# A change to a kernel

A Trainium2 kernel in raw Bass. Each change is traced through the code before it is run; then its result is given, and at the end why.

## The inputs

The reference program's inputs, by name, type and shape:

~~~text
L0_attn_x: float32 [1, 2048, 512]
L0_attn_w0: float32 [4, 128, 128]
L0_attn_w1: float32 [4, 128, 128]
L0_attn_w2: float32 [4, 128, 128]
L0_attn_W_qkv: float32 [512, 1536]
L0_attn_W_lr: float32 [512, 12]
L0_attn_b_lr: float32 [12]
L0_attn_W_proj: float32 [512, 512]
L0_attn_onorm_w: float32 [128]
L0_ffn_gate_weight: float32 [8, 512]
L0_ffn_gate_lora_A: float32 [16, 512]
L0_ffn_gate_lora_B: float32 [8, 16]
L0_ffn_gate_up_proj: float32 [8, 512, 512]
L0_ffn_down_proj: float32 [8, 256, 512]
L0_ffn_gup_lora_A: float32 [8, 16, 512]
L0_ffn_gup_lora_B: float32 [8, 512, 16]
L0_ffn_down_lora_A: float32 [8, 16, 256]
L0_ffn_down_lora_B: float32 [8, 512, 16]
L0_c: float32 [1, 512]
L0_wmod: float32 [512, 3072]
~~~

## The kernel

This version passes the check below. Parts that the changes do not touch are left out, as marked.

~~~python
from contextlib import ExitStack
import numpy as np
import concourse.bass as bass
from concourse import mybir
F32 = mybir.dt.float32
BF16 = mybir.dt.bfloat16
U32 = mybir.dt.uint32
ALU = mybir.AluOpType
ACT = mybir.ActivationFunctionType
AX = mybir.AxisListType.X
NC = 16
H = 4
NE = 8
NB = 2 * NC + NE
LNEPS = 1e-5
NSA, NSB, NSC = 3.4375, -4.78125, 2.03125
LRBASE = float(np.log(np.expm1(0.01)))
class Engine:
    def __init__(self, sem):
        self.sem, self.queue, self.count = sem, [], 0
    def play(self, eng):
        seen = {}
        for waits, issue, inc in self.queue:
            for sem, value in waits:
                if seen.get(id(sem), 0) < value:
                    eng.wait_ge(sem, value)
                    seen[id(sem)] = value
            ins = issue(eng)
            if inc is not None:
                ins.then_inc(*inc)
def adaln_block(nc, A, out, h2_dram, y_dram):
    ctx = ExitStack()
    with ctx:
        def sb(name, shape, dt=F32):
            return ctx.enter_context(nc.sbuf_tensor("t_" + name, shape, dt))
        def sem(name):
            return ctx.enter_context(nc.semaphore(name))
        PE, DVE, SCA, POOL, SP = [Engine(sem("e_" + n)) for n in ("pe", "dve", "act", "pool", "sp")]
        def op(e, issue, *after):
            e.count += 1
            e.queue.append(([w for w in after if w is not None], issue, (e.sem, 1)))
            return (e.sem, e.count)
        dsems = {}
        def dma(e, name, dst, src, *after, how=None):
            if name not in dsems:
                dsems[name] = [sem("d_" + name), 0]
            s = dsems[name]
            waits = [w for w in after if w is not None]
            if s[1]:
                waits.append((s[0], s[1]))
            s[1] += 16
            e.queue.append((waits, how or (lambda g: g.dma_start(dst, src)), (s[0], 16)))
            return (s[0], s[1])
        wqkv = sb("wqkv", [128, 4, 1536])
# ... lines 55 to 57 left out
        ident = sb("ident", [128, 128])
        identb = sb("identb", [128, 128], BF16)
        ones = sb("ones", [128, 128])
        half = sb("half", [128, 16])
        mhalf = sb("mhalf", [128, 16])
        wlr = sb("wlr", [128, 4, 12])
# ... lines 64 to 68 left out
        wn = sb("wn", [128, 3, H])
# ... lines 70 to 80 left out
        logits, top8, idf = [sb(n, [128, NC, NE]) for n in ("logits", "top8", "idf")]
        idx8 = sb("idx8", [128, NC, NE], U32)
        rmax = sb("rmax", [128, NC])[:, :]
        W = [sb(f"W{i}", [128, 512]) for i in range(3)]
        WT = [sb(f"WT{i}", [128, 512]) for i in range(3)]
        NT = 27648
        arena = sb("arena", [128, NT])
        small = sb("small", [128, 288])
        banks = [ctx.enter_context(nc.psum_tensor(f"bank{i}", [128, 512], F32)) for i in range(8)]
        block = ctx.enter_context(nc.Block())
        pos = [0]
        def at(n):
            o = pos[0]
            pos[0] += n
            assert pos[0] <= NT, pos[0]
            return arena[:, o:o + n]
        spos = [0]
        def sm(n):
            o = spos[0]
            spos[0] += n
            assert spos[0] <= 288
            return small[:, o:o + n]
        def h4(ap):
            return ap.rearrange("p (h d) -> p h d", h=H)
        def bc(ap, n=128):
            return ap.unsqueeze(2).to_broadcast([ap.shape[0], ap.shape[1], n])
        free = [(i, None) for i in range(8)]
        def take():
            i, t = free.pop(0)
            return i, banks[i], t
        def give(i, t):
            free.append((i, t))
        def products(dst, pairs, after, start=True, stop=True):
            def issue(g):
                for n, (o, l, r) in enumerate(pairs):
                    m = g.matmul(o, l, r, start=True, stop=True)
                return m
            return op(PE, issue, *after)
        def heads(bank, lhs, rhs, *after):
            c = [slice(128 * h, 128 * h + 128) for h in range(H)]
            return products(bank, [(bank[:, s], lhs[:, s], rhs[:, s]) for s in c], after)
        def summed(dst, pairs, *after):
            def issue(g):
                for n, (l, r) in enumerate(pairs):
                    m = g.matmul(dst, l, r, start=(n == 0), stop=(n == len(pairs) - 1))
                return m
            return op(PE, issue, *after)
        def turned(bank, src, n, idn, *after):
            def issue(g):
                for k in range(n):
                    m = g.transpose(bank[:, 128 * k:128 * k + 128], src[:, 128 * k:128 * k + 128], idn)
                return m
            return op(PE, issue, *after)
        def act(dst, src, f, *after, scale=1.0, bias=0.0):
            return op(SCA, lambda g: g.activation(dst, src, f, scale=scale, bias=bias), *after)
        def acopy(dst, src, *after):
            return op(SCA, lambda g: g.copy(dst, src), *after)
        def tt(e, dst, a, b, o, *after):
            return op(e, lambda g: g.tensor_tensor(dst, a, b, o), *after)
        def ts(e, dst, a, s1, s2, o0, o1, *after):
            return op(e, lambda g: g.tensor_scalar(dst, a, s1, s2, o0, o1) if s2 is not None
                      else g.tensor_scalar(dst, a, s1, None, o0), *after)
        def stt(dst, a, s, b, o0, o1, *after):
            return op(DVE, lambda g: g.scalar_tensor_tensor(out=dst, in0=a, scalar=s, in1=b, op0=o0, op1=o1), *after)
        def rsum(dst, src, *after):
            return op(DVE, lambda g: g.tensor_reduce(dst, src, AX, ALU.add), *after)
        def recip(dst, src, *after):
            return op(DVE, lambda g: g.reciprocal(dst, src), *after)
        t_m0 = op(POOL, lambda g: g.memset(ident[:, :], 0.0))
# ... lines 150 to 154 left out
        t_up = op(POOL, lambda g: g.affine_select(out=upper[:, :], in_=upper[:, :], compare_op=ALU.is_gt, fill=0.0,
                                                  base=0, pattern=[[1, 128]], channel_multiplier=-1), t_up)
        def counted(dst, n, step, mul, before=None):
            t = op(POOL, lambda g: g.iota(iti[:, 0:n], pattern=[[step, n]], base=0, channel_multiplier=mul), before)
            return op(DVE, lambda g: g.tensor_copy(dst, iti[:, 0:n]), t)
# ... lines 160 to 165 left out
        t_idb = op(DVE, lambda g: g.tensor_copy(identb[:, :], ident[:, :]), t_id)
# ... lines 167 to 173 left out
        ORDER = [1, 0, 2, 4, 3, 5]
        d_wm = {}
        def wmod_load(i):
            d_wm[i] = dma(SP, f"wm{i}", wm[i].rearrange("p (k n) -> p k n", k=4), wmod_v[:, :, 512 * i:512 * i + 512])
# ... lines 178 to 186 left out
        d_lr = dma(SCA, "wlr", wlr[:, :, :], A["W_lr"].rearrange("(k p) n -> p k n", p=128))
# ... lines 188 to 206 left out
        def mod_row(i):
            b, bank, fr = take()
            v = wm[i].rearrange("p (k n) -> p k n", k=4)
            t = summed(bank[:, :], [(cbc[:, 128 * k:128 * k + 128], v[:, k, :]) for k in range(4)], t_cb, d_wm[i], fr)
            return b, bank, t
        b, bank, t = mod_row(1)
        t_ca = ts(DVE, ca_b[:, :], bank[:, :], 1.0, None, ALU.add, None, t)
        give(b, t_ca)
        b, bank, t = mod_row(0)
        t_sa = acopy(sa_b[:, :], bank[:, :], t)
        give(b, t_sa)
        sq3 = [at(512) for _ in range(3)]
        nrm = [sm(4) for _ in range(3)]
        t_W, t_WT = [None] * 3, [None] * 3
# ... lines 221 to 230 left out
        hT = [at(512) for _ in range(2)]
        th = [at(512) for _ in range(2)]
        raw = [at(512) for _ in range(3)]
        sqp = at(1024)
        kl0, kl2, vl, qT, kT, vT = [[at(512) for _ in range(2)] for _ in range(6)]
# ... lines 236 to 238 left out
        tg, hb, sg2, hid, dgt, npp, dgb, dhm = Bf
        def bfa():
            return at(256).bitcast(BF16)
        NX, NXT, NA, NTT, NZ, NZT = [[bfa() for _ in range(3)] for _ in range(6)]
        XH, NAB = [[bfa() for _ in range(3)] for _ in range(2)]
        ap_t, ap_a, ap_s = [at(512) for _ in range(3)]
        assert pos[0] <= base + 6 * 2048 + 512
        pos[0] = after_mod
        osb, oT, h2, h2T = [at(512) for _ in range(4)]
        bst = sm(6)
        mv, rstd = [sm(2) for _ in range(2)], [sm(1) for _ in range(2)]
        z12, na12, e12, p12, s12, lr12 = [sm(12) for _ in range(5)] + [[sm(12) for _ in range(2)]]
        q12 = sm(12)
        n8, r8 = sm(8), sm(8)
        nss, nsr = [[sm(4) for _ in range(3)] for _ in range(2)]
        nb0, nb1, nb2 = [[sm(2).bitcast(BF16) for _ in range(3)] for _ in range(3)]
        wss, wsc = [[sm(4) for _ in range(3)] for _ in range(2)]
        oss, orr = sm(4), sm(4)
        mv2, bst2, rst2 = sm(2), sm(6), sm(1)
        R = {}
        def rd(name):
            return R.get(name)
        def prep(c):
            b2 = c % 2
            t = op(DVE, lambda g: g.bn_stats(bst, x1[:, c, :]), d_x[c])
            t = op(DVE, lambda g: g.bn_aggr(mv[b2], bst), t)
            t = ts(DVE, rstd[b2], mv[b2][:, 1:2], LNEPS, None, ALU.add, None, t)
            t = tt(POOL, rstd[b2], rstd[b2], mhalf[:, 0:1], ALU.pow, t, t_mhalf)
            yield
            yield
            t = ts(DVE, hA, x1[:, c, :], mv[b2][:, 0:1], rstd[b2], ALU.subtract, ALU.mult, t, rd("hA"))
            t = tt(POOL, hA, hA, ca_b[:, :], ALU.mult, t, t_ca)
            t_h = tt(POOL, hA, hA, sa_b[:, :], ALU.add, t, t_sa)
            for _ in range(4):
                yield
# ... lines 274 to 276 left out
            t_hT = acopy(hT[b2], bank[:, :], t, rd(("hT", b2)))
            give(b, t_hT)
            yield
            yield
            hk = [hT[b2][:, 128 * k:128 * k + 128] for k in range(4)]
            t_raw = {}
            L = {}
            lr = rates(hk, t_hT, lr12[b2], L, b2)
            pending = []
            for j in (1, 0, 2):
                b, bank, fr = take()
                for k in range(4):
                    t = product(bank[:, :], hk[k], wqkv[:, k, 512 * j:512 * j + 512], k, 4, t_hT, fr, *d_wq)
                    next(lr, None)
                    if k == 1 and pending:
                        pending.pop()()
                    yield
                ta = act(th[j % 2 or j // 2], bank[:, :], ACT.Tanh, t, rd(("th", j % 2 or j // 2)), scale=0.5)
                def silu(j=j, ta=ta, b=b, bank=bank):
                    t = stt(raw[j], th[j % 2 or j // 2], 1.0, bank[:, :], ALU.add, ALU.mult, ta, rd(("raw", j)))
                    R["th", j % 2 or j // 2] = t
                    give(b, t)
                    t_raw[j] = t
                    if j != 2:
                        R["sq", j] = tt(POOL, sqp[:, 512 * j:512 * j + 512], raw[j], raw[j], ALU.mult, t)
                pending.append(silu)
                next(lr, None)
                yield
            pending.pop()()
            R["hT", b2] = t
            for _ in lr:
                yield
            t = rsum(n8, sqp.rearrange("p (h d) -> p h d", h=8), R["sq", 0], R["sq", 1])
            t = tt(POOL, n8, n8, half[:, 0:8], ALU.pow, t)
            out_t = {}
            b, bank, fr = take()
            tv = turned(bank, raw[2], 4, ident[:, :], t_raw[2], fr)
            out_t["vT"] = acopy(vT[b2], bank[:, :], tv, rd(("vT", b2)))
            give(b, out_t["vT"])
            out_t["vl"] = tt(POOL, h4(vl[b2]), h4(raw[2]), bc(L["r"][:, 4:8]), ALU.mult, L["t"], t_raw[2], rd(("vl", b2)))
            R["raw", 2] = tv
            yield
            yield
            t = ts(DVE, n8, n8, 2e-5, None, ALU.add, None, t)
# ... lines 321 to 327 left out
            for name, n, dst, ts_ in (("kT", 1, kT, tk), ("qT", 0, qT, tq)):
# ... lines 329 to 335 left out
            tb = tt(POOL, h4(kl2[b2]), h4(raw[1]), bc(L["r"][:, 8:12]), ALU.mult, L["t"], tk, rd(("kl2", b2)))
            tc = tt(POOL, h4(kl0[b2]), h4(raw[1]), bc(L["r"][:, 0:4]), ALU.mult, L["t"], tk, rd(("kl0", b2)))
            out_t["kl2"], out_t["kl0"] = tb, tc
            PREP[c] = out_t
        def rates(hk, t_hT, dst, res, b2):
            b, bank, fr = take()
            for k in range(4):
                t = product(bank[:, 0:12], hk[k], wlr[:, k, :], k, 4, t_hT, fr, d_lr)
            t = tt(DVE, z12, bank[:, 0:12], blr[:, :], ALU.add, t, t_blr)
            give(b, t)
            yield
            t = stt(na12, z12, -1.0, z12, ALU.mult, ALU.min, t)
            te = act(e12, na12, ACT.Exp, t)
            yield
            yield
            t = ts(DVE, s12, e12, 2.0, None, ALU.add, None, te)
            yield
            t = recip(s12, s12, t)
            yield
            t = tt(DVE, s12, s12, e12, ALU.mult, t)
            yield
            t = tt(DVE, q12, s12, s12, ALU.mult, t)
            yield
            t = ts(DVE, p12, q12, 1.0 / 15, None, ALU.mult, None, t)
            yield
            for n in (13, 11, 9, 7, 5, 3):
                t = stt(p12, p12, 1.0 / n, q12, ALU.add, ALU.mult, t)
                yield
            t = stt(p12, p12, 1.0, s12, ALU.add, ALU.mult, t)
            t2 = ts(DVE, z12, z12, 0.0, None, ALU.max, None, t)
            yield
            res["r"], res["t"] = dst, stt(dst, p12, 2.0, z12, ALU.mult, ALU.add, t2)
        def product(dst, l, r, k, n, *after):
            return op(PE, lambda g: g.matmul(dst, l, r, start=(k == 0), stop=(k == n - 1)), *after)
        PREP = {}
        def ttt(c):
            P, b2 = PREP[c], c % 2
            b, gbank, fr = take()
            t_g = heads(gbank, kT[b2], W[0], P["kT"], t_W[0], fr)
            bh_, hbank, fr = take()
            t_hb = heads(hbank, kT[b2], W[2], t_W[2], fr)
            R["kT", b2] = t_hb
# ... lines 378 to 380 left out
            t_tg = act(tg, gbank[:, :], ACT.Tanh, t_g, scale=0.5)
            t_hbs = acopy(hb, hbank[:, :], t_hb)
            give(bh_, t_hbs)
            t_sg = stt(sg2, tg, 1.0, gbank[:, :], ALU.add, ALU.mult, t_tg)
            give(b, t_sg)
            t_hid = tt(POOL, hid, sg2, hb, ALU.mult, t_sg, t_hbs)
            t_dhm = tt(DVE, dhm, dbank[:, :], sg2, ALU.mult, t_d, t_sg)
            yield
            t_dg = tt(DVE, dgt, dbank[:, :], hb, ALU.mult, t_hbs)
            give(bd, t_dg)
            src = {1: (hid, vl[b2], t_hid, P["vl"], 4e-7), 2: (kl2[b2], dhm, P["kl2"], t_dhm, 4e-7)}
            order = (2, 1, 0)
            t_x, t_r, t_xt, t_a, t_t, t_z, t_n = [{} for _ in range(7)]
            def gradient(i):
                l, r, w1_, w2_, eps = src[i]
                b, bank, fr = take()
                t = heads(bank, l, r, w1_, w2_, fr)
                R[{1: ("vl", b2), 2: ("kl2", b2), 0: ("kl0", b2)}[i]] = t
                t_x[i] = acopy(XH[i], bank[:, :], t)
                give(b, t_x[i])
            def squares(i):
                t = tt(POOL, sq3[i], XH[i], XH[i], ALU.mult, t_x[i])
                t_r[i] = rsum(nss[i], h4(sq3[i]), t)
            def norm_sum(i):
                b, bank, fr = take()
                t = summed(bank[:, 0:4], [(ones[:, :], nss[i])], t_r[i], fr)
                t = op(DVE, lambda g: g.tensor_copy(nb0[i], bank[:, 0:4]), t)
                give(b, t)
                t_n[i] = tt(POOL, nb1[i], nb0[i], half[:, 0:4], ALU.pow, t)
            def normed(i):
                t = ts(DVE, nb2[i], nb1[i], src[i][4], None, ALU.add, None, t_n[i])
                t = recip(nsr[i], nb2[i], t)
                t_x[i] = tt(DVE, h4(NX[i]), h4(XH[i]), bc(nsr[i]), ALU.mult, t)
            def transposed(i):
                b, bank, fr = take()
                bb = bank[:, 0:256].bitcast(BF16)
                t = turned(bb, NX[i], 4, identb[:, :], t_x[i], t_idb, fr)
                t_xt[i] = acopy(NXT[i], bb, t)
                give(b, t_xt[i])
            gradient(2)
# ... lines 421 to 423 left out
            gradient(1)
            yield
            t_dgb = stt(dgb, npp, 2.0, dgt, ALU.add, ALU.mult, t, t_dg)
            src[0] = (kl0[b2], dgb, P["kl0"], t_dgb, 8e-7)
            yield
            squares(2)
            gradient(0)
            yield
            squares(1)
            norm_sum(2)
            yield
            squares(0)
            norm_sum(1)
            yield
            normed(2)
            transposed(2)
            yield
            norm_sum(0)
            normed(1)
            transposed(1)
            yield
            def gram(i, it):
                b, bank, fr = take()
                t = heads(bank, NXT[i], NXT[i], t_xt[i], fr)
                t_a[i] = acopy(NA[i], bank[:, :], t)
                give(b, t_a[i])
                last = (NX, NXT)[it]
                t_z[i] = ts(DVE, NZ[i], last[i], NSA, None, ALU.mult, None, (t_x, t_xt)[it][i])
            def poly(i):
                b, bank, fr = take()
                t = heads(bank, NA[i], NA[i], t_a[i], fr)
                t_t[i] = acopy(NTT[i], bank[:, :], t)
                give(b, t_t[i])
                ta = ts(DVE, NAB[i], NA[i], NSB, None, ALU.mult, None, t_a[i])
                tb = ts(DVE, NTT[i], NTT[i], NSC, None, ALU.mult, None, t_t[i])
                t_t[i] = tt(DVE, NTT[i], NTT[i], NAB[i], ALU.add, tb, ta)
            def step(i, it):
                b, bank, fr = take()
                l, r = (NTT[i], NX[i]) if it == 0 else (NX[i], NTT[i])
                t = heads(bank, l, r, t_t[i], fr)
                t = acopy(NZT[i], bank[:, :], t)
                give(b, t)
                t_x[i] = tt(DVE, NX[i] if it == 0 else sq3[i], NZT[i], NZ[i], ALU.add, t, t_z[i])
            def added(i):
                t = tt(DVE, WT[i][:, :], sq3[i], WT[i][:, :], ALU.add, t_x[i], t_WT[i])
                t = act(sq3[i], WT[i][:, :], ACT.Square, t)
                t = rsum(wss[i], h4(sq3[i]), t)
                t_n[i] = tt(POOL, wss[i], wss[i], half[:, 0:4], ALU.pow, t)
            gram(2, 0)
            yield
            gram(1, 0)
            yield
            normed(0)
            poly(2)
            transposed(0)
            yield
            poly(1)
            yield
            gram(0, 0)
            step(2, 0)
            yield
            transposed(2)
            step(1, 0)
            yield
            poly(0)
            transposed(1)
            yield
            gram(2, 1)
            step(0, 0)
            yield
            gram(1, 1)
            transposed(0)
            yield
            poly(2)
            yield
            poly(1)
            gram(0, 1)
            yield
            step(2, 1)
            yield
            poly(0)
            step(1, 1)
            yield
            added(2)
            step(0, 1)
            yield
            added(1)
            yield
            added(0)
            yield
            for i in order:
                t = ts(DVE, wss[i], wss[i], 1e-5, None, ALU.add, None, t_n[i])
                t = recip(wsc[i], wss[i], t)
                t = tt(DVE, wsc[i], wsc[i], wn[:, i, :], ALU.mult, t, t_wn)
                t_WT[i] = tt(DVE, h4(WT[i][:, :]), h4(WT[i][:, :]), bc(wsc[i]), ALU.mult, t)
                b, bank, fr = take()
                t = turned(bank, WT[i], 4, ident[:, :], t_WT[i], fr)
                t_W[i] = acopy(W[i][:, :], bank[:, :], t, rd(("W", i)))
                give(b, t_W[i])
                yield
        def apply_(c):
# ... lines 525 to 528 left out
            ta = act(ap_t, bank[:, :], ACT.Tanh, tg_, scale=0.5)
# ... lines 530 to 537 left out
            t = tt(DVE, ap_s, ap_a, hbank[:, :], ALU.mult, th_, t)
# ... lines 539 to 543 left out
            t_o = acopy(osb, bank[:, :], t)
            t = act(ap_t, bank[:, :], ACT.Square, t)
            give(b, t)
            yield
            yield
            yield
            t = rsum(oss, h4(ap_t), t)
# ... lines 551 to 553 left out
            yield
            yield
            t = tt(DVE, h4(osb), h4(osb), bc(orr), ALU.mult, t)
# ... lines 557 to 559 left out
            t = acopy(oT, bank[:, :], t)
            give(b, t)
            yield
# ... lines 563 to 567 left out
            t_x1 = tt(DVE, x1[:, c, :], x1[:, c, :], bank[:, :], ALU.add, t)
# ... lines 569 to 573 left out
            t = ts(DVE, rst2, mv2[:, 1:2], LNEPS, None, ALU.add, None, t)
            t = tt(POOL, rst2, rst2, mhalf[:, 0:1], ALU.pow, t)
            yield
            yield
            t = ts(DVE, h2, x1[:, c, :], mv2[:, 0:1], rst2, ALU.subtract, ALU.mult, t, rd("h2s"), rd("h2"))
            t = tt(POOL, h2, h2, cb_b[:, :], ALU.mult, t, t_cbm)
            t = tt(POOL, h2, h2, sb_b[:, :], ALU.add, t, t_sbm)
            R["h2s"] = dma(SP, "h2s", h2_dram[128 * c:128 * c + 128, :], h2, t)
            yield
            yield
            yield
# ... lines 585 to 588 left out
            t_h2 = acopy(h2T, bank[:, :], t, rd("h2T"))
            give(b, t_h2)
            yield
# ... lines 592 to 596 left out
            tl = op(DVE, lambda g: g.tensor_copy(logits[:, c, :], bank[:, 0:NE]), t)
            give(b, tl)
            R["logits"] = tl
        def choose():
            every = lambda ap: ap.to_broadcast([128, NC, NE])
            t = op(DVE, lambda g: g.tensor_reduce(rmax, logits[:, :, :], AX, ALU.max), R["logits"])
            t = tt(DVE, logits[:, :, :], logits[:, :, :], bc(rmax, NE), ALU.subtract, t)
            t = act(logits[:, :, :], logits[:, :, :], ACT.Exp, t)
            for c in range(NC):
                t1 = op(DVE, lambda g, c=c: g.max(top8[:, c, :], logits[:, c, :]), t)
            for c in range(NC):
                t2 = op(DVE, lambda g, c=c: g.max_index(idx8[:, c, :], top8[:, c, :], logits[:, c, :]), t1)
            t2 = op(DVE, lambda g: g.tensor_copy(idf[:, :, :], idx8[:, :, :]), t2)
            both = [oh[0][:, :, :], oh[1][:, :, :]]
            for k in range(2):
                t3 = tt(DVE, both[k], every(iota8[:, :].unsqueeze(1)), every(idf[:, :, k:k + 1]), ALU.is_equal, t2, t_io)
            t4 = tt(DVE, rmax.unsqueeze(2), top8[:, :, 0:1], top8[:, :, 1:2], ALU.add, t1)
            t4 = recip(rmax, rmax, t4)
            for k in range(2):
                t4 = tt(DVE, wk[:, k, :].unsqueeze(2), top8[:, :, k:k + 1], rmax.unsqueeze(2), ALU.mult, t4)
            return t3, t4
# ... lines 618 to 674 left out
        for _ in prep(0):
            pass
        for row, dst in ((4, cb_b), (3, sb_b)):
# ... lines 678 to 686 left out
        def gate_row(row, dst, factor):
            b, bank, t = mod_row(row)
            t1 = ts(DVE, dst, bank[:, :], 0.0, 2.0, ALU.is_ge, ALU.mult, t)
            t2 = ts(DVE, tmpg, bank[:, :], -1.0, None, ALU.mult, None, t1)
            t2 = tt(DVE, tmpg, bank[:, :], tmpg, ALU.max, t2)
            give(b, t2)
            t2 = ts(DVE, tmpg, tmpg, 0.25, factor, ALU.max, ALU.mult, t2)
            return stt(dst, dst, -1.0, tmpg, ALU.add, ALU.mult, t2)
# ... lines 695 to 703 left out
        def all_of(*gs):
            for g in gs:
                yield from g
        HOPS_A, HOPS_P, SLOTS = 32, 46, 28
        for c in range(NC + 1):
            fills = []
            if c >= 1:
                fills.append([apply_(c - 1), HOPS_A, 0])
            if c + 1 < NC:
                fills.append([prep(c + 1), HOPS_P, 0])
            if c < NC:
                for n, _ in enumerate(ttt(c)):
                    for f in fills:
                        while f[2] < f[1] * (n + 1) / SLOTS:
                            next(f[0], None)
                            f[2] += 1
            while fills:
                fills = [f for f in fills if next(f[0], f) is not f]
# ... lines 722 to 730 left out
        def piece(n):
            cut[0] += n
            return scr[:, cut[0] - n:cut[0]]
# ... lines 734 to 744 left out
        RING = 8
# ... lines 746 to 760 left out
        def gather(b):
            r = b % RING
            d_g[b] = dma(POOL, f"g{r}", None, None, *(endp if b < RING else [R["xg", r]]), t_slot,
                         how=lambda g: g.indirect_dma_start(
                             out=xg[r], out_offset=None, in_=h2_dram,
                             in_offset=bass.IndirectOffsetOnAxis(ap=slot_tok[:, b:b + 1], axis=0)))
# ... lines 767 to 793 left out
        def block_expert(b):
            def issue(g):
                which[b] = g.value_load(ebu[0:1, b:b + 1], min_val=0, max_val=NE - 1)
            PE.queue.append(([t_eb], issue, None))
        st = {}
        def block_turn(b):
            bb, bank, fr = take()
            t = turned(bank, xg[b % RING], 4, ident[:, :], d_g[b], fr)
            R["xg", b % RING] = t
            if b + RING < NB:
                gather(b + RING)
            t = acopy(xT[b % 2], bank[:, :], t, rd(("xT", b % 2)))
            give(bb, t)
            st["xT", b] = t
# ... lines 808 to 811 left out
            def issue(g):
                for k in range(4):
                    m = g.matmul(bank[:, :], xT[u][:, 128 * k:128 * k + 128],
                                 gup_e[:, bass.ds(which[b], 1), 512 * k:512 * k + 512], start=(k == 0), stop=(k == 3))
                return m
# ... lines 817 to 824 left out
        def block_down(b):
            u = b % 2
            bb, bank, fr = take()
            t = turned(bank, fs[u], 2, ident[:, :], st["fs", b], fr)
            R["fs", u] = t
            t = acopy(fT[u], bank[:, 0:256], t, rd(("fT", u)))
            give(bb, t)
            st["fT", b] = t
# ... lines 833 to 835 left out
            def issue(g):
                for k in range(2):
                    m = g.matmul(bank[:, :], fT[u][:, 128 * k:128 * k + 128],
                                 dwn_e[:, bass.ds(which[b], 1), 512 * k:512 * k + 512], start=(k == 0), stop=(k == 1))
                return m
# ... lines 841 to 873 left out
        def _(g):
            PE.play(g)
        @block.vector
        def _(g):
            DVE.play(g)
        @block.scalar
        def _(g):
            SCA.play(g)
        @block.gpsimd
        def _(g):
            POOL.play(g)
        @block.sync
        def _(g):
            SP.play(g)
def kernel(**inputs):
# ... lines 889 to 906 left out
    arrays, A = {}, {}
    for name, v in a.items():
        v = _np.ascontiguousarray(v)
        arrays["in_" + name] = v
        A[name] = nc.dram_tensor("in_" + name, v.shape, _mybir.dt.from_np(v.dtype), kind="ExternalInput").ap()
    out = nc.dram_tensor("out_x", (2048, 512), _mybir.dt.float32, kind="ExternalOutput").ap()
    h2d = nc.dram_tensor("h2_scratch", (2048, 512), _mybir.dt.float32, kind="Internal").ap()
    yd = nc.dram_tensor("y_scratch", (128 * NB, 512), _mybir.dt.float32, kind="Internal").ap()
# ... lines 915 to 918 left out
~~~

## The check

Each version is built for the chip and then run in the instruction-level simulator with its race detector on. The run must end, and the outputs must be finite and agree with the reference within bounds. A version can fail by a data race, a semaphore race, a deadlock, NaN or inf, wrong values, a read of memory that it has not written, or a refusal by the build. The simulator fills memory that was never written with NaN and refuses most reads of bytes that still belong to an earlier tile.

## Change 1, to the kernel above

~~~diff
--- before.py
+++ after.py
@@ -14,6 +14,8 @@
 NB = 2 * NC + NE
 LNEPS = 1e-5
 NSA, NSB, NSC = 3.4375, -4.78125, 2.03125
+TURNS = ("S" * 3 + "A" * 3 + "S" * 12 + "2" * 4 + "1" * 4 + "0" * 4 + ("P" + "L" * 0) * 7 + "L"
+         + "2210P1A0PL" * 3 + "210210210APL" * 30)
 LRBASE = float(np.log(np.expm1(0.01)))
 class Engine:
     def __init__(self, sem):
@@ -255,69 +257,65 @@
         wss, wsc = [[sm(4) for _ in range(3)] for _ in range(2)]
         oss, orr = sm(4), sm(4)
         mv2, bst2, rst2 = sm(2), sm(6), sm(1)
+        def spread(works, turns):
+            running = {}
+            for name in turns:
+                if name in works:
+                    if name not in running:
+                        running[name] = works[name]()
+                    yield next(running[name], None)
+            for name in works:
+                yield from running.get(name) or works[name]()
         R = {}
         def rd(name):
             return R.get(name)
         def prep(c):
             b2 = c % 2
             t = op(DVE, lambda g: g.bn_stats(bst, x1[:, c, :]), d_x[c])
+            yield
             t = op(DVE, lambda g: g.bn_aggr(mv[b2], bst), t)
+            yield
             t = ts(DVE, rstd[b2], mv[b2][:, 1:2], LNEPS, None, ALU.add, None, t)
             t = tt(POOL, rstd[b2], rstd[b2], mhalf[:, 0:1], ALU.pow, t, t_mhalf)
             yield
-            yield
             t = ts(DVE, hA, x1[:, c, :], mv[b2][:, 0:1], rstd[b2], ALU.subtract, ALU.mult, t, rd("hA"))
+            yield
             t = tt(POOL, hA, hA, ca_b[:, :], ALU.mult, t, t_ca)
+            yield
             t_h = tt(POOL, hA, hA, sa_b[:, :], ALU.add, t, t_sa)
-            for _ in range(4):
-                yield
+            yield
             b, bank, fr = take()
             t = turned(bank, hA, 4, ident[:, :], t_h, fr)
             R["hA"] = t
             t_hT = acopy(hT[b2], bank[:, :], t, rd(("hT", b2)))
             give(b, t_hT)
-            yield
+            HK[c] = t_hT
             yield
             hk = [hT[b2][:, 128 * k:128 * k + 128] for k in range(4)]
             t_raw = {}
-            L = {}
-            lr = rates(hk, t_hT, lr12[b2], L, b2)
-            pending = []
             for j in (1, 0, 2):
                 b, bank, fr = take()
                 for k in range(4):
                     t = product(bank[:, :], hk[k], wqkv[:, k, 512 * j:512 * j + 512], k, 4, t_hT, fr, *d_wq)
-                    next(lr, None)
-                    if k == 1 and pending:
-                        pending.pop()()
                     yield
-                ta = act(th[j % 2 or j // 2], bank[:, :], ACT.Tanh, t, rd(("th", j % 2 or j // 2)), scale=0.5)
-                def silu(j=j, ta=ta, b=b, bank=bank):
-                    t = stt(raw[j], th[j % 2 or j // 2], 1.0, bank[:, :], ALU.add, ALU.mult, ta, rd(("raw", j)))
-                    R["th", j % 2 or j // 2] = t
-                    give(b, t)
-                    t_raw[j] = t
-                    if j != 2:
-                        R["sq", j] = tt(POOL, sqp[:, 512 * j:512 * j + 512], raw[j], raw[j], ALU.mult, t)
-                pending.append(silu)
-                next(lr, None)
-                yield
-            pending.pop()()
+                n = j % 2 or j // 2
+                ta = act(th[n], bank[:, :], ACT.Tanh, t, rd(("th", n)), scale=0.5)
+                yield
+                t_raw[j] = stt(raw[j], th[n], 1.0, bank[:, :], ALU.add, ALU.mult, ta, rd(("raw", j)))
+                R["th", n] = t_raw[j]
+                give(b, t_raw[j])
+                yield
+                if j != 2:
+                    R["sq", j] = tt(POOL, sqp[:, 512 * j:512 * j + 512], raw[j], raw[j], ALU.mult, t_raw[j])
+                    yield
+                if j == 0:
+                    tn = rsum(n8, sqp.rearrange("p (h d) -> p h d", h=8), R["sq", 0], R["sq", 1])
+                    yield
+                    tn = tt(POOL, n8, n8, half[:, 0:8], ALU.pow, tn)
+                    yield
             R["hT", b2] = t
-            for _ in lr:
-                yield
-            t = rsum(n8, sqp.rearrange("p (h d) -> p h d", h=8), R["sq", 0], R["sq", 1])
-            t = tt(POOL, n8, n8, half[:, 0:8], ALU.pow, t)
             out_t = {}
-            b, bank, fr = take()
-            tv = turned(bank, raw[2], 4, ident[:, :], t_raw[2], fr)
-            out_t["vT"] = acopy(vT[b2], bank[:, :], tv, rd(("vT", b2)))
-            give(b, out_t["vT"])
-            out_t["vl"] = tt(POOL, h4(vl[b2]), h4(raw[2]), bc(L["r"][:, 4:8]), ALU.mult, L["t"], t_raw[2], rd(("vl", b2)))
-            R["raw", 2] = tv
-            yield
-            yield
-            t = ts(DVE, n8, n8, 2e-5, None, ALU.add, None, t)
+            t = ts(DVE, n8, n8, 2e-5, None, ALU.add, None, tn)
             yield
             t = recip(r8, n8, t)
             yield
@@ -325,7 +323,7 @@
             yield
             tq = tt(DVE, h4(raw[0]), h4(raw[0]), bc(r8[:, 0:4]), ALU.mult, t)
             yield
-            for name, n, dst, ts_ in (("kT", 1, kT, tk), ("qT", 0, qT, tq)):
+            for name, n, dst, ts_ in (("kT", 1, kT, tk), ("vT", 2, vT, t_raw[2]), ("qT", 0, qT, tq)):
                 b, bank, fr = take()
                 t = turned(bank, raw[n], 4, ident[:, :], ts_, fr)
                 R["raw", n] = t
@@ -333,21 +331,25 @@
                 give(b, ta)
                 out_t[name] = ta
                 yield
-            tb = tt(POOL, h4(kl2[b2]), h4(raw[1]), bc(L["r"][:, 8:12]), ALU.mult, L["t"], tk, rd(("kl2", b2)))
-            tc = tt(POOL, h4(kl0[b2]), h4(raw[1]), bc(L["r"][:, 0:4]), ALU.mult, L["t"], tk, rd(("kl0", b2)))
-            out_t["kl2"], out_t["kl0"] = tb, tc
+            lr, t_lr = RATES[c]
+            out_t["vl"] = tt(POOL, h4(vl[b2]), h4(raw[2]), bc(lr[:, 4:8]), ALU.mult, t_lr, t_raw[2], rd(("vl", b2)))
+            yield
+            out_t["kl2"] = tt(POOL, h4(kl2[b2]), h4(raw[1]), bc(lr[:, 8:12]), ALU.mult, t_lr, tk, rd(("kl2", b2)))
+            yield
+            out_t["kl0"] = tt(POOL, h4(kl0[b2]), h4(raw[1]), bc(lr[:, 0:4]), ALU.mult, t_lr, tk, rd(("kl0", b2)))
+            R["k in raw"], R["v in raw"] = out_t["kl0"], out_t["vl"]
             PREP[c] = out_t
-        def rates(hk, t_hT, dst, res, b2):
-            b, bank, fr = take()
-            for k in range(4):
-                t = product(bank[:, 0:12], hk[k], wlr[:, k, :], k, 4, t_hT, fr, d_lr)
+        def rates(c):
+            b, bank, fr = take()
+            t = summed(bank[:, 0:12], [(hT[c % 2][:, 128 * k:128 * k + 128], wlr[:, k, :]) for k in range(4)],
+                       HK[c], fr, d_lr)
+            R["hT of rates"] = t
             t = tt(DVE, z12, bank[:, 0:12], blr[:, :], ALU.add, t, t_blr)
             give(b, t)
             yield
             t = stt(na12, z12, -1.0, z12, ALU.mult, ALU.min, t)
             te = act(e12, na12, ACT.Exp, t)
             yield
-            yield
             t = ts(DVE, s12, e12, 2.0, None, ALU.add, None, te)
             yield
             t = recip(s12, s12, t)
@@ -364,169 +366,139 @@
             t = stt(p12, p12, 1.0, s12, ALU.add, ALU.mult, t)
             t2 = ts(DVE, z12, z12, 0.0, None, ALU.max, None, t)
             yield
-            res["r"], res["t"] = dst, stt(dst, p12, 2.0, z12, ALU.mult, ALU.add, t2)
+            RATES[c] = lr12[c % 2], stt(lr12[c % 2], p12, 2.0, z12, ALU.mult, ALU.add, t2)
         def product(dst, l, r, k, n, *after):
             return op(PE, lambda g: g.matmul(dst, l, r, start=(k == 0), stop=(k == n - 1)), *after)
-        PREP = {}
-        def ttt(c):
+        PREP, RATES, HK, GRAD = {}, {}, {}, {}
+        def start(c):
             P, b2 = PREP[c], c % 2
-            b, gbank, fr = take()
-            t_g = heads(gbank, kT[b2], W[0], P["kT"], t_W[0], fr)
             bh_, hbank, fr = take()
-            t_hb = heads(hbank, kT[b2], W[2], t_W[2], fr)
-            R["kT", b2] = t_hb
+            t_hb = heads(hbank, kT[b2], W[2], P["kT"], t_W[2], fr)
+            yield
+            t_hbs = acopy(hb, hbank[:, :], t_hb)
+            give(bh_, t_hbs)
+            yield
             bd, dbank, fr = take()
             t_d = heads(dbank, vT[b2], WT[1], P["vT"], t_WT[1], fr)
             R["vT", b2] = t_d
+            yield
+            b, gbank, fr = take()
+            t_g = heads(gbank, kT[b2], W[0], t_W[0], fr)
+            R["kT", b2] = t_g
+            yield
             t_tg = act(tg, gbank[:, :], ACT.Tanh, t_g, scale=0.5)
-            t_hbs = acopy(hb, hbank[:, :], t_hb)
-            give(bh_, t_hbs)
+            yield
+            t_dg = tt(DVE, dgt, dbank[:, :], hb, ALU.mult, t_hbs, t_d)
+            yield
             t_sg = stt(sg2, tg, 1.0, gbank[:, :], ALU.add, ALU.mult, t_tg)
             give(b, t_sg)
+            yield
+            t_dhm = tt(DVE, dhm, dbank[:, :], sg2, ALU.mult, t_d, t_sg)
+            give(bd, t_dhm)
+            GRAD[2] = (kl2[b2], dhm, P["kl2"], t_dhm, 4e-7)
+            yield
             t_hid = tt(POOL, hid, sg2, hb, ALU.mult, t_sg, t_hbs)
-            t_dhm = tt(DVE, dhm, dbank[:, :], sg2, ALU.mult, t_d, t_sg)
-            yield
-            t_dg = tt(DVE, dgt, dbank[:, :], hb, ALU.mult, t_hbs)
-            give(bd, t_dg)
-            src = {1: (hid, vl[b2], t_hid, P["vl"], 4e-7), 2: (kl2[b2], dhm, P["kl2"], t_dhm, 4e-7)}
-            order = (2, 1, 0)
-            t_x, t_r, t_xt, t_a, t_t, t_z, t_n = [{} for _ in range(7)]
-            def gradient(i):
-                l, r, w1_, w2_, eps = src[i]
-                b, bank, fr = take()
-                t = heads(bank, l, r, w1_, w2_, fr)
-                R[{1: ("vl", b2), 2: ("kl2", b2), 0: ("kl0", b2)}[i]] = t
-                t_x[i] = acopy(XH[i], bank[:, :], t)
-                give(b, t_x[i])
-            def squares(i):
-                t = tt(POOL, sq3[i], XH[i], XH[i], ALU.mult, t_x[i])
-                t_r[i] = rsum(nss[i], h4(sq3[i]), t)
-            def norm_sum(i):
-                b, bank, fr = take()
-                t = summed(bank[:, 0:4], [(ones[:, :], nss[i])], t_r[i], fr)
-                t = op(DVE, lambda g: g.tensor_copy(nb0[i], bank[:, 0:4]), t)
-                give(b, t)
-                t_n[i] = tt(POOL, nb1[i], nb0[i], half[:, 0:4], ALU.pow, t)
-            def normed(i):
-                t = ts(DVE, nb2[i], nb1[i], src[i][4], None, ALU.add, None, t_n[i])
-                t = recip(nsr[i], nb2[i], t)
-                t_x[i] = tt(DVE, h4(NX[i]), h4(XH[i]), bc(nsr[i]), ALU.mult, t)
-            def transposed(i):
+            GRAD[1] = (hid, vl[b2], t_hid, P["vl"], 4e-7)
+            yield
+            t = stt(npp, tg, -1.0, sg2, ALU.add, ALU.mult, t_sg)
+            yield
+            t = stt(npp, tg, 2.0, npp, ALU.mult, ALU.subtract, t)
+            yield
+            t = stt(dgb, npp, 2.0, dgt, ALU.add, ALU.mult, t, t_dg)
+            GRAD[0] = (kl0[b2], dgb, P["kl0"], t, 8e-7)
+        def newton(i, c):
+            l, r, w1_, w2_, eps = GRAD[i]
+            b, bank, fr = take()
+            t = heads(bank, l, r, w1_, w2_, fr)
+            R[{1: "vl", 2: "kl2", 0: "kl0"}[i], c % 2] = t
+            yield
+            t_xh = acopy(XH[i], bank[:, :], t)
+            give(b, t_xh)
+            yield
+            t = tt(POOL, sq3[i], XH[i], XH[i], ALU.mult, t_xh)
+            yield
+            t = rsum(nss[i], h4(sq3[i]), t)
+            yield
+            b, bank, fr = take()
+            t = summed(bank[:, 0:4], [(ones[:, :], nss[i])], t, fr)
+            yield
+            t = op(DVE, lambda g: g.tensor_copy(nb0[i], bank[:, 0:4]), t)
+            give(b, t)
+            yield
+            t = tt(POOL, nb1[i], nb0[i], half[:, 0:4], ALU.pow, t)
+            yield
+            t = ts(DVE, nb2[i], nb1[i], eps, None, ALU.add, None, t)
+            yield
+            t = recip(nsr[i], nb2[i], t)
+            yield
+            t_x = tt(DVE, h4(NX[i]), h4(XH[i]), bc(nsr[i]), ALU.mult, t)
+            yield
+            for it in range(2):
                 b, bank, fr = take()
                 bb = bank[:, 0:256].bitcast(BF16)
-                t = turned(bb, NX[i], 4, identb[:, :], t_x[i], t_idb, fr)
-                t_xt[i] = acopy(NXT[i], bb, t)
-                give(b, t_xt[i])
-            gradient(2)
-            t = stt(npp, tg, -1.0, sg2, ALU.add, ALU.mult, t_sg)
-            yield
-            t = stt(npp, tg, 2.0, npp, ALU.mult, ALU.subtract, t)
-            gradient(1)
-            yield
-            t_dgb = stt(dgb, npp, 2.0, dgt, ALU.add, ALU.mult, t, t_dg)
-            src[0] = (kl0[b2], dgb, P["kl0"], t_dgb, 8e-7)
-            yield
-            squares(2)
-            gradient(0)
-            yield
-            squares(1)
-            norm_sum(2)
-            yield
-            squares(0)
-            norm_sum(1)
-            yield
-            normed(2)
-            transposed(2)
-            yield
-            norm_sum(0)
-            normed(1)
-            transposed(1)
-            yield
-            def gram(i, it):
+                t = turned(bb, NX[i], 4, identb[:, :], t_x, t_idb, fr)
+                yield
+                t_xt = acopy(NXT[i], bb, t)
+                give(b, t_xt)
+                yield
                 b, bank, fr = take()
-                t = heads(bank, NXT[i], NXT[i], t_xt[i], fr)
-                t_a[i] = acopy(NA[i], bank[:, :], t)
-                give(b, t_a[i])
-                last = (NX, NXT)[it]
-                t_z[i] = ts(DVE, NZ[i], last[i], NSA, None, ALU.mult, None, (t_x, t_xt)[it][i])
-            def poly(i):
+                t = heads(bank, NXT[i], NXT[i], t_xt, fr)
+                yield
+                t_a = acopy(NA[i], bank[:, :], t)
+                give(b, t_a)
+                yield
                 b, bank, fr = take()
-                t = heads(bank, NA[i], NA[i], t_a[i], fr)
-                t_t[i] = acopy(NTT[i], bank[:, :], t)
-                give(b, t_t[i])
-                ta = ts(DVE, NAB[i], NA[i], NSB, None, ALU.mult, None, t_a[i])
-                tb = ts(DVE, NTT[i], NTT[i], NSC, None, ALU.mult, None, t_t[i])
-                t_t[i] = tt(DVE, NTT[i], NTT[i], NAB[i], ALU.add, tb, ta)
-            def step(i, it):
+                t = heads(bank, NA[i], NA[i], t_a, fr)
+                yield
+                ta = ts(DVE, NAB[i], NA[i], NSB, None, ALU.mult, None, t_a)
+                yield
+                t_t = acopy(NTT[i], bank[:, :], t)
+                give(b, t_t)
+                yield
+                t_z = ts(DVE, NZ[i], (NX, NXT)[it][i], NSA, None, ALU.mult, None, (t_x, t_xt)[it])
+                yield
+                t = ts(DVE, NTT[i], NTT[i], NSC, None, ALU.mult, None, t_t)
+                yield
+                t_t = tt(DVE, NTT[i], NTT[i], NAB[i], ALU.add, t, ta)
+                yield
                 b, bank, fr = take()
                 l, r = (NTT[i], NX[i]) if it == 0 else (NX[i], NTT[i])
-                t = heads(bank, l, r, t_t[i], fr)
+                t = heads(bank, l, r, t_t, fr)
+                yield
                 t = acopy(NZT[i], bank[:, :], t)
                 give(b, t)
-                t_x[i] = tt(DVE, NX[i] if it == 0 else sq3[i], NZT[i], NZ[i], ALU.add, t, t_z[i])
-            def added(i):
-                t = tt(DVE, WT[i][:, :], sq3[i], WT[i][:, :], ALU.add, t_x[i], t_WT[i])
-                t = act(sq3[i], WT[i][:, :], ACT.Square, t)
-                t = rsum(wss[i], h4(sq3[i]), t)
-                t_n[i] = tt(POOL, wss[i], wss[i], half[:, 0:4], ALU.pow, t)
-            gram(2, 0)
-            yield
-            gram(1, 0)
-            yield
-            normed(0)
-            poly(2)
-            transposed(0)
-            yield
-            poly(1)
-            yield
-            gram(0, 0)
-            step(2, 0)
-            yield
-            transposed(2)
-            step(1, 0)
-            yield
-            poly(0)
-            transposed(1)
-            yield
-            gram(2, 1)
-            step(0, 0)
-            yield
-            gram(1, 1)
-            transposed(0)
-            yield
-            poly(2)
-            yield
-            poly(1)
-            gram(0, 1)
-            yield
-            step(2, 1)
-            yield
-            poly(0)
-            step(1, 1)
-            yield
-            added(2)
-            step(0, 1)
-            yield
-            added(1)
-            yield
-            added(0)
-            yield
-            for i in order:
-                t = ts(DVE, wss[i], wss[i], 1e-5, None, ALU.add, None, t_n[i])
-                t = recip(wsc[i], wss[i], t)
-                t = tt(DVE, wsc[i], wsc[i], wn[:, i, :], ALU.mult, t, t_wn)
-                t_WT[i] = tt(DVE, h4(WT[i][:, :]), h4(WT[i][:, :]), bc(wsc[i]), ALU.mult, t)
-                b, bank, fr = take()
-                t = turned(bank, WT[i], 4, ident[:, :], t_WT[i], fr)
-                t_W[i] = acopy(W[i][:, :], bank[:, :], t, rd(("W", i)))
-                give(b, t_W[i])
-                yield
+                yield
+                t_x = tt(DVE, NX[i] if it == 0 else sq3[i], NZT[i], NZ[i], ALU.add, t, t_z)
+                yield
+            t_u = tt(DVE, WT[i][:, :], sq3[i], WT[i][:, :], ALU.add, t_x, t_WT[i])
+            yield
+            t = act(sq3[i], WT[i][:, :], ACT.Square, t_u)
+            yield
+            t = rsum(wss[i], h4(sq3[i]), t)
+            yield
+            t = tt(POOL, wss[i], wss[i], half[:, 0:4], ALU.pow, t)
+            yield
+            t = ts(DVE, wss[i], wss[i], 1e-5, None, ALU.add, None, t)
+            yield
+            t = recip(wsc[i], wss[i], t)
+            yield
+            t = tt(DVE, wsc[i], wsc[i], wn[:, i, :], ALU.mult, t, t_wn)
+            yield
+            t_WT[i] = tt(DVE, h4(WT[i][:, :]), h4(WT[i][:, :]), bc(wsc[i]), ALU.mult, t)
+            yield
+            b, bank, fr = take()
+            t = turned(bank, WT[i], 4, ident[:, :], t_WT[i], fr)
+            yield
+            t_W[i] = acopy(W[i][:, :], bank[:, :], t, rd(("W", i)))
+            give(b, t_W[i])
         def apply_(c):
             P, b2 = PREP[c], c % 2
             b, bank, fr = take()
             tg_ = heads(bank, W[0], qT[b2], P["qT"], t_W[0], fr)
             R["W", 0] = tg_
-            ta = act(ap_t, bank[:, :], ACT.Tanh, tg_, scale=0.5)
+            yield
+            ta = act(ap_t, bank[:, :], ACT.Tanh, tg_, rd("ap_t"), scale=0.5)
+            yield
             bh_, hbank, fr = take()
             th_ = heads(hbank, W[2], qT[b2], t_W[2], fr)
             R["W", 2] = th_
@@ -535,60 +507,62 @@
             t = stt(ap_a, ap_t, 1.0, bank[:, :], ALU.add, ALU.mult, ta)
             give(b, t)
             yield
-            t = tt(DVE, ap_s, ap_a, hbank[:, :], ALU.mult, th_, t)
+            t = tt(DVE, ap_s, ap_a, hbank[:, :], ALU.mult, th_, t, rd("ap_s"))
             give(bh_, t)
             yield
             b, bank, fr = take()
             t = heads(bank, ap_s, W[1], t, t_W[1], fr)
             R["W", 1] = t
-            t_o = acopy(osb, bank[:, :], t)
-            t = act(ap_t, bank[:, :], ACT.Square, t)
-            give(b, t)
-            yield
-            yield
-            yield
-            t = rsum(oss, h4(ap_t), t)
+            R["ap_s"] = t
+            yield
+            ts_ = act(ap_t, bank[:, :], ACT.Square, t)
+            yield
+            t_o = acopy(osb, bank[:, :], t, rd("osb"))
+            give(b, t_o)
+            yield
+            t = rsum(oss, h4(ap_t), ts_)
+            R["ap_t"] = t
+            yield
             t = ts(DVE, oss, oss, 0.25 / 128, LNEPS, ALU.mult, ALU.add, t)
             t = tt(POOL, orr, oss, mhalf[:, 0:4], ALU.pow, t)
             yield
-            yield
-            yield
-            t = tt(DVE, h4(osb), h4(osb), bc(orr), ALU.mult, t)
+            t = tt(DVE, h4(osb), h4(osb), bc(orr), ALU.mult, t, t_o)
             yield
             b, bank, fr = take()
             t = turned(bank, osb, 4, ident[:, :], t, fr)
-            t = acopy(oT, bank[:, :], t)
+            R["osb"] = t
+            yield
+            t = acopy(oT, bank[:, :], t, rd("oT"))
             give(b, t)
-            yield
             yield
             b, bank, fr = take()
             for k in range(4):
                 t = product(bank[:, :], oT[:, 128 * k:128 * k + 128], wproj[:, k, :], k, 4, t, t_wp, fr)
                 yield
+            R["oT"] = t
             t_x1 = tt(DVE, x1[:, c, :], x1[:, c, :], bank[:, :], ALU.add, t)
             give(b, t_x1)
             yield
             t = op(DVE, lambda g: g.bn_stats(bst2, x1[:, c, :]), t_x1)
             yield
             t = op(DVE, lambda g: g.bn_aggr(mv2, bst2), t)
+            yield
             t = ts(DVE, rst2, mv2[:, 1:2], LNEPS, None, ALU.add, None, t)
             t = tt(POOL, rst2, rst2, mhalf[:, 0:1], ALU.pow, t)
             yield
-            yield
             t = ts(DVE, h2, x1[:, c, :], mv2[:, 0:1], rst2, ALU.subtract, ALU.mult, t, rd("h2s"), rd("h2"))
+            yield
             t = tt(POOL, h2, h2, cb_b[:, :], ALU.mult, t, t_cbm)
+            yield
             t = tt(POOL, h2, h2, sb_b[:, :], ALU.add, t, t_sbm)
             R["h2s"] = dma(SP, "h2s", h2_dram[128 * c:128 * c + 128, :], h2, t)
             yield
-            yield
-            yield
-            yield
             b, bank, fr = take()
             t = turned(bank, h2, 4, ident[:, :], t, fr)
             R["h2"] = t
+            yield
             t_h2 = acopy(h2T, bank[:, :], t, rd("h2T"))
             give(b, t_h2)
-            yield
             yield
             b, bank, fr = take()
             t = summed(bank[:, 0:NE], [(h2T[:, 128 * k:128 * k + 128], gwm[:, k, :]) for k in range(4)], t_h2, t_gw, fr)
@@ -672,7 +646,7 @@
             give(b, t)
             return t, t_pos, t_eb
         t_blr = ts(DVE, blr[:, :], blr[:, :], LRBASE, None, ALU.add, None, d_blr)
-        for _ in prep(0):
+        for part in spread({"P": lambda: prep(0), "L": lambda: rates(0)}, "P" * 7 + "L" + "PL" * 14):
             pass
         for row, dst in ((4, cb_b), (3, sb_b)):
             b, bank, t = mod_row(row)
@@ -701,24 +675,17 @@
             t = summed(bank[:, 0:NE], [(gwlA[:, 128 * k:128 * k + 128], gwlB[:, :])], d_gA, d_gB, fr)
             t_gw = stt(gwm[:, k, :], bank[:, 0:NE], 2.0, gwm[:, k, :], ALU.mult, ALU.add, t, d_gw)
             give(b, t_gw)
-        def all_of(*gs):
-            for g in gs:
-                yield from g
-        HOPS_A, HOPS_P, SLOTS = 32, 46, 28
         for c in range(NC + 1):
-            fills = []
+            works = {}
+            if c < NC:
+                works.update({"S": lambda: start(c), "2": lambda: newton(2, c), "1": lambda: newton(1, c),
+                              "0": lambda: newton(0, c)})
             if c >= 1:
-                fills.append([apply_(c - 1), HOPS_A, 0])
+                works["A"] = lambda: apply_(c - 1)
             if c + 1 < NC:
-                fills.append([prep(c + 1), HOPS_P, 0])
-            if c < NC:
-                for n, _ in enumerate(ttt(c)):
-                    for f in fills:
-                        while f[2] < f[1] * (n + 1) / SLOTS:
-                            next(f[0], None)
-                            f[2] += 1
-            while fills:
-                fills = [f for f in fills if next(f[0], f) is not f]
+                works.update({"P": lambda: prep(c + 1), "L": lambda: rates(c + 1)})
+            for part in spread(works, TURNS):
+                pass
         endp = [(e.sem, e.count) for e in (PE, DVE, SCA, POOL)] + [R["h2s"]]
         pos[0] = 0
         gup, dwn = at(NE * 2048), at(NE * 1024)
~~~

### Trace

1. Hunks in order.
- `TURNS`: a string of work letters.
- `spread`: steps named generators in that order, then drains them.
- `prep`: one operation per yield; `HK[c]`; touches `hT`, `th`, `raw`, `sqp`, `n8`; `vT` joins the transpose loop; `vl`, `kl2`, `kl0` use `RATES[c]`.
- `rates(c)`: its own generator; touches `z12` to `lr12` and one bank.
- `ttt` is split into `start(c)` (`hb`, `tg`, `sg2`, `dgt`, `dhm`, `hid`, `npp`, `dgb`, fills `GRAD`) and `newton(i, c)` (`XH`, `sq3`, `nss`, `nb0..2`, `NX`, `NXT`, `NA`, `NTT`, `NZ`, `WT`, `W`, one bank at a time).
- `apply_`: yields placed differently, new waits on `ap_t`, `ap_s`, `osb`, `oT`.
- The drivers of `prep(0)` and the main loop now use `spread`.
- No allocation changes, so no space sum is needed.

2. Does `rates` start before `HK[c]` exists? `prep` yields after bn_stats (1), bn_aggr (2), the pow (3), the hA `ts` (4), two POOL multiplies and adds (5, 6), and the 7th `next` runs `HK[c] = t_hT`. Both strings give seven "P" before the first "L". Closed by `("P" + "L" * 0) * 7 + "L"`. Part of `prep` is left out around the transpose; its printed use of `t` is unchanged.

3. Is `RATES[c]` set before `prep` reads it? `rates` has 7 yields up to `p12`, 6 in the loop and 1 after `t2`, so its 15th `next` stores `RATES[c]`. `prep` needs 7 + 12 products + 6 for tanh and silu + 2 squares + 2 for `n8` + 4 scalings + 3 transposes = 36 yields first. In the first driver there are 15 L and 21 P. In `TURNS`, L reaches 4 after the three long groups with P at 13, then one each per short group: L 15, P 24. This closes.

4. Is `GRAD` filled before `newton`? `start` receives 3 + 12 = 15 S turns. `GRAD[2]` is set at the 8th, `GRAD[1]` at the 9th, `GRAD[0]` at the 12th. The letters "2", "1", "0" come afterwards. The lambdas in `works` capture `c`, but each spread is consumed inside the same trip. Closed.

5. Can `free.pop(0)` run empty, or waits form a cycle? After `start`, three newtons hold one bank each, apply at most two, prep one, rates one: 7 of 8. During `start`, `dbank` and one other are held, with apply's two. Every wait token comes from an operation already queued, so dependencies on printed lines point backwards. No cycle.

6. `hT[b2]` is also read by `rates`, while `R["hT of rates"]` has no printed reader. The later overwriting acopy for chunk c+2 waits for its own PE transpose. That transpose has a higher PE count than the chunk c rates matmuls, queued one trip earlier. The Trainium skill's TensorE page states that MATMULs complete in program order, so the count covers them.

7. `raw[1]` is read by the POOL op for `kl0`, and `R["k in raw"]` has no printed reader. The next `prep` writes `raw[1]` after a PE product, after `hT`, after a transpose that waits on `t_h`, a POOL count later than `kl0`. `vl` is likewise earlier on POOL. A larger value of the POOL semaphore counts all these increments. Closed.

8. `apply_` reorders Square and the copy: both are on ScalarE, `give(b, t_o)` names the later one, and the following multiply gains `t_o`. `ap_s` and `ap_t` gain waits on their readers. Closed on the printed parts; some lines of `apply_` are left out.

9. `newton` turns several local functions into one generator. When are the operands of each issue function evaluated? `op` only queues the lambda; `PLAY` time is in `@block.vector`, through `ins = issue(eng)`, after all generators have finished. The helpers `act`, `acopy`, `ts`, `tt`, `stt`, `summed`, `turned` and `heads` receive APs as arguments, so each call fixes its bank. One line bypasses the helpers:
`t = op(DVE, lambda g: g.tensor_copy(nb0[i], bank[:, 0:4]), t)`.
Its `bank` is the variable of `newton`, not a value.

10. Does anything rebind `bank` in that scope afterwards? Yes: per `it`, three takes (transpose, gram, poly) and a fourth for the step, over two trips 8 takes, then one for `turned(bank, WT[i], ...)`. That is 9 rebindings. When `DVE.play` calls the lambda, `bank` is the bank of the final WT transpose. Before the change the line stood in `norm_sum(i)`, where each call had its own `bank` and rebound nothing after it. The `i` in the lambda stays right.

11. Which accesses result? For i = 2, c = 0: `summed(bank[:, 0:4], ...)` writes bank X. The copy waits for that PE count and then reads columns 0:4 of bank Y, the bank of the ninth later take. `give(b, t)` frees X against the copy, which never touches X; Y carries no token for the copy. Y's number depends on the left-out takes and the interleaving, so X = Y can occur by chance, but there are 3 × 16 = 48 such copies with differing interleavings.

12. Is the read of Y ordered with Y's users? Earlier PE writes are, through the count. A PE write to Y queued after the `summed` (other newtons or prep can take turns between `summed` and the copy, rates soon after) waits only for Y's own last reader, often an ACT acopy. Nothing printed makes it wait for this DVE copy unless a data chain happens to pass a later DVE count. An ACT acopy of Y can likewise overlap the DVE read. The Trainium skill's PSUM page says different engines on one bank and quadrant at once collide, reads against reads included.

13. Can the other deferred lambdas fail alike? In `apply_` the logits copy also uses `bank`, but it follows the last printed take. bn_stats and bn_aggr use `x1`, `c`, `mv`, which are not rebound. Only the norm copy is affected.

14. If every such access were ordered after all, `nb0` would hold four columns of an unrelated product instead of the sum of squares; the normalisation would be wrong and the output too (F), or a negative value under the pow could give NaN (E). Ranking: the wrong bank operand is certain; the unordered access between VectorE and TensorE or ScalarE on that bank is expected to be met early among 48 copies, before outputs are compared. The forecast is a data race on PSUM, with wrong values next.

Verdict before the run: it fails with a data race (chance of passing: 3 in 100).

### Result

The version produced NaN or inf.

~~~text
NonfiniteError: t_small has 262 nan elements, 51.171875%
~~~

## Trying a fix

Steps 9 to 11 and 14 found it. The message's 262 NaN at 51.171875% means 512 elements, a [128, 4] tile: likely `nb1`, half-negative `nb0` under pow. The repair must fix `bank` at queueing time; the other printed lambdas need no such cure.

~~~diff
--- before.py
+++ after.py
@@ -423,5 +423,5 @@
             t = summed(bank[:, 0:4], [(ones[:, :], nss[i])], t, fr)
             yield
-            t = op(DVE, lambda g: g.tensor_copy(nb0[i], bank[:, 0:4]), t)
+            t = op(DVE, lambda g, bank=bank: g.tensor_copy(nb0[i], bank[:, 0:4]), t)
             give(b, t)
             yield
~~~

The default argument keeps the bank that `summed` wrote, so the copy waits for the right PE count, reads the sum of squares, and `give(b, t)` guards the bank it read. Counts, waits and space totals stay as they are. The remaining risk is a fault hidden by the early NaN, such as a missing wait in the reordered `apply_` or `prep`, partly left out; the printed reuse chains were found ordered, so a pass is likely. Chance of passing: 89 in 100.

The patched version passed the check.

The run confirms that binding `bank` in the norm copy is enough: the NaN is gone and the check passes, though the patched version was not run on a chip. The patch cures the fault, adds no wait and gives up no part of the change. The run does not show that the NaN sat in `nb1`, which the try calls likely. No other printed place needs mending.

## Why change 1 failed

The rule is Python's: a closure binds the variable, not its value. The helpers only queue work, and `ins = issue(eng)` in `play` calls each lambda after every generator has finished. Before the change `bank` was local to one call of `norm_sum(i)`, which took no further bank. A chip would execute the same wrong operand and be harmed too (not run).

The trace in hindsight. Steps 9 to 11 found the cause and their count of nine holds. Step 14 went wrong in its ranking: it expected the race to be "met early among 48 copies" and put NaN behind it. Step 12 supports that only with "Nothing printed makes it wait" and "unless a data chain happens to pass a later DVE count". It names no PE write or ScalarE read as the partner for the first copy, so a possible race was ranked above a consequence of a certain wrong operand.

The printed chain points further: the copy feeds `tt(POOL, nb1[i], nb0[i], half[:, 0:4], ALU.pow, t)` at the generator's next turn. The lines that fill `half` are left out; if it holds one half, as its name says, and the wrong bank holds data of both signs, NaN can be expected in the first trip. Step 14 mentioned this only as something that "could" happen. No run shows whether the race exists; the patched version has no such misdirected read.

Step 6 also says the rates matmuls of chunk c are queued "one trip earlier" than the overwrite for c+2; they are queued two trips earlier, and its conclusion stands. Step 1 says that `prep` has one operation per yield, which is not exact: its third turn queues the `ts` and the power, and its seventh the transpose and the `acopy`. The turn counts in steps 2 and 3 do not rest on it and hold.

To carry over. Wherever a function or generator queues lambdas for later, as when separate helpers are merged into one generator, check each lambda for variables that its enclosing scope rebinds before the lambda is called. Then follow the wrong operand through its next arithmetic, such as a power of a possibly negative value, before ranking an unproved race above it.
